# A change to a kernel

A Trainium2 kernel in raw Bass. Each change is traced through the code before it is run; then its result is given, and at the end why.

## The inputs

The reference program's inputs, by name, type and shape:

~~~text
x: float32 [4, 1024, 512]
ctx_1024: float32 [4, 64, 512]
fside_Bx16xSxS2_0: float32 [4, 16, 1024, 64]
L0_xattn_wq: float32 [512, 1024]
L0_xattn_bq: float32 [1024]
L0_xattn_wk: float32 [512, 1024]
L0_xattn_bk: float32 [1024]
L0_xattn_wv: float32 [512, 1024]
L0_xattn_bv: float32 [1024]
L0_xattn_wo: float32 [1024, 512]
L0_xattn_bo: float32 [512]
L0_xattn_ln_g: float32 [512]
L0_xattn_ln_b: float32 [512]
L1_xattn_ln1_g: float32 [512]
L1_xattn_ln1_b: float32 [512]
L1_xattn_ln2_g: float32 [512]
L1_xattn_ln2_b: float32 [512]
L1_xattn_ln3_g: float32 [512]
L1_xattn_ln3_b: float32 [512]
L1_xattn_a1_wq: float32 [512, 512]
L1_xattn_a1_wk: float32 [512, 512]
L1_xattn_a1_wv: float32 [512, 512]
L1_xattn_a1_wo: float32 [512, 512]
L1_xattn_a1_bo: float32 [512]
L1_xattn_a2_wq: float32 [512, 512]
L1_xattn_a2_wk: float32 [512, 512]
L1_xattn_a2_wv: float32 [512, 512]
L1_xattn_a2_wo: float32 [512, 512]
L1_xattn_a2_bo: float32 [512]
L1_xattn_ff_w1: float32 [512, 4096]
L1_xattn_ff_b1: float32 [4096]
L1_xattn_ff_w2: float32 [2048, 512]
L1_xattn_ff_b2: float32 [512]
L1_xattn_d_q1: float32 [1]
L1_xattn_d_k1: float32 [1]
L1_xattn_d_v1: float32 [1]
L1_xattn_d_w1: float32 [1]
L1_xattn_d_q2: float32 [1]
L1_xattn_d_k2: float32 [1]
L1_xattn_d_v2: float32 [1]
L1_xattn_d_w2: float32 [1]
~~~

## The kernel

This version passes the check below. Parts that the changes do not touch are left out, as marked.

~~~python
from contextlib import ExitStack
import concourse.bass as bass
from concourse import mybir
F32 = mybir.dt.float32
F32R = mybir.dt.float32r
BF16 = mybir.dt.bfloat16
FP16 = mybir.dt.float16
ALU = mybir.AluOpType
ACT = mybir.ActivationFunctionType
AX = mybir.AxisListType.X
P = 128
B, S, D = 4, 1024, 512
SC = 64
H = 16
DK0, DH = 64, 32
CH = 512
NC = S // CH
NT = CH // P
KT = D // P
PAIRS = H // 2
HG = H // 4
FF = 2048
FT = FF // P
KEYT = S // P
UNITS = HG * NT * 4
CHUNKS = B * NC
STEPS0 = 2 * NT
ROUND = 12582912.0
HALF = 1024.0
EPS0, EPS1 = 1e-6, 1e-5
Q_LOW, Q_HIGH = -128.0, 127.0
W_HIGH = 255.0
F_ORDER = ("g0", "a0", "g1", "d0", "a1", "g2", "d1", "a2", "g3", "d2", "a3", "d3")
F_STEPS = [(g[0], int(g[1]), i) for g in F_ORDER for i in range(4)]
F_AT = {step: k for k, step in enumerate(F_STEPS)}
NF = len(F_STEPS)
PIECES = 2 * len(F_ORDER)
F_RING = 3
PIECE_END = [4 * (v // 2) + (3 if F_ORDER[v // 2][0] == "d" else 2 * (v % 2) + 1) for v in range(PIECES)]
LAG_T = 5
A_SLOTS = 18
A_TAIL = 12
S_SLOTS = UNITS + LAG_T + 2
M_SLOTS = 23
class Plan:
    def __init__(self, ends, late=range(0)):
        self.ends = ends
        self.late = late
def host_quarters(in_A, in_S, m_slots):
# ... lines 50 to 56 stand in the diff
    for s in range(M_SLOTS):
        ends.append(first + 4 * in_S + 4 * sum(1 for m in m_slots if m <= s))
# ... lines 59 to 65 stand in the diff
def host_plan(n):
    return FROM_A if begins_in_A(n) else FROM_S
def steps_ending(plan, i):
    if not 0 <= i < len(plan.ends):
        return range(0)
    return range(plan.ends[i - 1] // 4 if i else 0, plan.ends[i] // 4)
LAG_HIGH, LAG_LOW, LAG_KEEP = 2, 3, 4
def steps_due(plan, lag, i):
    def ended(i):
        last = max(j - (lag if j in plan.late else 1) for j in range(i - lag, i + 1))
        last = min(last, len(plan.ends) - 1)
        return plan.ends[last] // 4 if last >= 0 else 0
    return range(ended(i - 1), ended(i))
def pieces_due(plan, lag, i):
    return [v + F_RING for k in steps_due(plan, lag, i) for v in range(PIECES - F_RING) if PIECE_END[v] == k]
def piece_order():
    slot, nth, last, count, latest = {}, {}, {}, [0] * 4, [None] * 4
# ... lines 83 to 89 stand in the diff
            slot[n, v], nth[n, v], last[n, v] = i, count[i], latest[i]
            latest[i] = (n, v)
    return slot, nth, last, {key: after for after, key in last.items() if key is not None}
MIXED = ("M0", "N0", "M1", "N1")
FIRST = [(0, "q1"), (0, "k1"), (0, "v1")]
def split_on_chip(key):
    return key[1] in MIXED or key in FIRST
def block_order():
    order, slot = [], {}
    for b in range(B):
        first = [(NC * b + c, name) for c in range(NC) for name in ("M0", "N0", "M1", "N1", "q1", "k1", "v1")]
        later = [(NC * b + c, name) for c in range(NC) for name in ("o1", "q2", "o2")]
        for i, key in enumerate(first):
            slot[key] = (1, 0, 2)[i % 3]
        for key in later:
            slot[key] = 1 if key[1] == "q2" else 0
        order += first + later
    landed, count = {}, [0] * 3
    for key in order:
        count[slot[key]] += 16 if split_on_chip(key) else 32
        landed[key] = count[slot[key]]
    return order, slot, landed
BLOCKS, SLOT, LANDED = block_order()
PIECE_SLOT, PIECE_NTH, PIECE_LAST, PIECE_NEXT = piece_order()
KEPT = {"q1": 0, "k1": 1, "v1": 2, "o1": 3, "q2": 4, "o2": 5}
PREP = ["o1", "q2", "o2"]
PREP_IN = {0: ["o1"], 1: ["q2", "o2"]}
def mixed_row(key):
    n, name = key
    return (0 if name[0] == "M" else 8) + B * int(name[1]) + n // NC
def occupant_before(key):
    same = [k for k in BLOCKS[:BLOCKS.index(key)] if SLOT[k] == SLOT[key]]
    return same[-1] if same else None
def bank_fills():
    first = [("ctxT", i) for i in range(2)] + [("k0", q) for q in range(4)]
    first += [("wqT", m) for m in range(PAIRS)] + [("crow", q, h) for q in range(4) for h in range(2)]
    first += [("M", 0, j, q, h) for j in range(KT) for q in range(2) for h in range(2)] + [("v0", q) for q in range(4)]
    first += [("M", 1, j, q, h) for j in range(KT) for q in range(2) for h in range(2)]
    first += [("N", m, g, h) for m in range(PAIRS) for g in range(2) for h in range(2)]
    first += [("k2", i) for i in range(2)] + [("v2", i) for i in range(2)]
    fills = [(*key, n % 8) for n, key in enumerate(first)]
    for b in range(B):
        for n in range(NC * b, NC * b + NC):
            fills += [("xT", n, k, 2 + k) for k in range(KT)]
            for i in range(STEPS0):
                fills += [("s0", n, i, 0), ("p0T", n, i, 1)]
            fills += [("o0", n, t, 2 + t) for t in range(NT)]
            fills += [("h1T", n, k, k) for k in range(KT)]
            fills += [("q1", n, m, (4, 5, 0, 1)[m]) for m in range(HG)]
            fills += [("k1", n, m, 2 + m) for m in range(HG)]
            fills += [("v1", n, t, t) for t in range(NT)]
        for n in range(NC * b, NC * b + NC):
            fills += [("s1", n, u, 2 * ((u + n) % 2)) for u in range(UNITS)]
            fills += [("p1T", n, u, 4) for u in range(UNITS)]
            fills += [("a1", n, hg, 5) for hg in range(HG)]
            fills += [("o1", n, t, t % 2) for t in range(NT)]
            fills += [("h2T", n, k, 2 + k) for k in range(KT)]
            fills += [("q2", n, m, m) for m in range(HG)]
            for t in range(NT):
                fills += [("s2", n, t, (4, 2)[t % 2]), ("p2T", n, t, 0), ("a2", n, t, 1)]
            fills += [("o2", n, t, (4, 5, 2, 3)[t]) for t in range(NT)]
            fills += [("h3T", n, k, ((0, 1, 4, 5), (4, 5, 0, 1))[n % NC][k]) for k in range(KT)]
    for n in range(CHUNKS):
        fills += [("f", n, k, 6 + k % 2) for k in range(NF)]
    place, count = {}, [0] * 8
    for *key, bank in fills:
        place[tuple(key)] = (bank, count[bank])
        count[bank] += 1
    return place
FILL = bank_fills()
ORDER = {key: n for n, key in enumerate(FILL)}
EARLY_CONSTS = ("L0_xattn_bk", "L0_xattn_bq", "L0_xattn_bv")
N_CONST = 6 + 7 + 8
SPLITS = ["k0a", "k0b", "v0a", "v0b", "o0a", "o0b", "k2", "v2"]
RAWS = ["k0a", "k0b", "q0a", "q0b", "v0a", "v0b", "o0a", "o0b", "k2", "v2"]
N_RAW = 3
SPLIT_END = {"k0a": ("k0", 1), "k0b": ("k0", 3), "v0a": ("v0", 1), "v0b": ("v0", 3), "o0a": ("N", 3, 1, 1),
             "o0b": ("N", 7, 1, 1), "k2": ("k2", 1), "v2": ("v2", 1)}
GROUPS = [("M", half, j) for half in range(2) for j in range(KT)] + [("N", m) for m in range(PAIRS)]
GROUP_DMAS = {"M": 1, "N": 4}
# ... lines 170 to 176 left out
def build(nc, a, out):
    ctx = ExitStack()
    with ctx:
# ... lines 180 to 241 left out
        q1.append(sb("q1_odd", [P, HG, CH], BF16))
        k1.append(sb("k1_odd", [P, HG, CH], BF16))
# ... lines 244 to 257 left out
        (_, mixed2) = scope([("pad_mixed2", [P, 4, 512], F32), ("mixed2", [P, 4, 512], F32)])
        fw_hi, fw_lo = [], []
        unsplit = scope([(f"unsplit{i}", [P, 1024], F32) for i in range(2 * F_RING)])[1::2]
        for i in range(F_RING):
            fw_hi.append(sb(f"fw_hi{i}", [P, 1024], F32R))
            fw_lo.append(sb(f"fw_lo{i}", [P, 1024], F32R))
        fw_hi.append(fourth[0])
        fw_lo.append(fourth[1])
# ... lines 266 to 364 left out
        def wait_filled(eng, key):
            i, n = FILL[key]
            eng.wait_ge(filled[i], n + 1)
# ... lines 368 to 392 left out
        def first_in_S(n):
            return NC * A_SLOTS if begins_in_A(n - 1) else 0
# ... lines 395 to 419 left out
        def _(sp):
# ... lines 421 to 465 left out
            for name in ("q0b", "v0a", "v0b", "o0a", "o0b"):
                load_raw(name)
            wait_emptied(sp, ("crow", 3, 1))
            sp.dma_start(crows.rearrange("b p n -> p b n"), crow_all[:]).then_inc(small_stored.sem, 16)
            for j in range(KT):
                store_rows_M(0, j)
            load_raw("k2")
            for j in range(KT):
                store_rows_M(1, j)
            load_raw("v2")
            for m in range(4):
                store_rows_N(m)
            for m in range(4, PAIRS):
                store_rows_N(m)
            sp.wait_ge(kv2_rounded.sem, kv2_rounded.at(("k2", 1)))
            sp.dma_start(k2s, k2q[:]).then_inc(small_stored.sem, 16)
            sp.wait_ge(kv2_rounded.sem, kv2_rounded.at(("v2", 1)))
            sp.dma_start(v2s.rearrange("(g p) d -> p g d", p=P), v2q[:]).then_inc(small_stored.sem, 16)
            for i in range(STAGED):
                wait_group_stored(sp, len(GROUPS) - STAGED + i)
            sp.wait_ge(small_stored.sem, small_stored.at("v2s"))
            def load_block(key):
                n, name = key
                last = occupant_before(key)
                if last is not None:
                    wait_block_used(sp, last)
                if last in FIRST:
                    sp.wait_ge(block_kept[last], 32)
                if name == "q2":
                    wait_filled(sp, ("a1", n, HG - 1))
                if SLOT[key] == 2 and n >= NC:
                    wait_filled(sp, ("f", NC * (n // NC) - 2, NF - 1))
                if name in PREP:
                    wait_prep_kept(sp, name)
                s = SLOT[key]
                if name in MIXED:
                    sp.dma_start(w_mixed[s][:].rearrange("p k n -> p (k n)"), mixed[mixed_row(key)]).then_inc(w_loaded[s], 16)
                elif key in FIRST:
                    sp.dma_start(w_mixed[s][:], source(name)).then_inc(w_loaded[s], 16)
                else:
                    sp.dma_start(flat(w_hi[s]), kept[KEPT[name], 0]).then_inc(w_loaded[s], 16)
                    sp.dma_start(flat(w_lo[s]), kept[KEPT[name], 1]).then_inc(w_loaded[s], 16)
            def keep_block(key):
                s = SLOT[key]
                sp.wait_ge(block_lo_done.sem, block_lo_done.at((*key, 3)))
                sp.dma_start(kept[KEPT[key[1]], 0], flat(w_hi[s])).then_inc(block_kept[key], 16)
                sp.dma_start(kept[KEPT[key[1]], 1], flat(w_lo[s])).then_inc(block_kept[key], 16)
            def load_piece(n, v):
                r = PIECE_SLOT[n, v]
                if PIECE_LAST[n, v] is not None:
                    before, piece = PIECE_LAST[n, v]
                    wait_filled(sp, ("f", before, PIECE_END[piece]))
                if n == 0:
                    if v >= F_RING:
                        wait_piece_kept(sp, v - F_RING)
                    w, row, col = SOURCE[F_ORDER[v // 2]]
                    if F_ORDER[v // 2][0] == "d":
                        src = a[w][row + 256 * (v % 2):row + 256 * (v % 2) + 256, :]
                    else:
                        src = a[w][:, col + 256 * (v % 2):col + 256 * (v % 2) + 256]
                    n_cols = src.shape[1]
                    sp.dma_start(unsplit[r][:].rearrange("p (k n) -> p k n", n=n_cols),
                                 src.rearrange("(k p) n -> p k n", p=P)).then_inc(raw_piece_loaded[r].sem, 16)
                    return
                if r == F_RING:
                    wait_filled(sp, ("a1", n, HG - 1))
                if n == 1 and v >= PIECES - F_RING:
                    wait_piece_kept(sp, v)
                sp.dma_start(fw_hi[r][:].bitcast(F32), pieces[v, 0]).then_inc(f_loaded[r], 16)
                sp.dma_start(fw_lo[r][:].bitcast(F32), pieces[v, 1]).then_inc(f_loaded[r], 16)
            def keep_piece(v):
                r = PIECE_SLOT[0, v]
                sp.wait_ge(piece_lo_done.sem, piece_lo_done.at(v))
                sp.dma_start(pieces[v, 0], fw_hi[r][:].bitcast(F32)).then_inc(piece_kept[r].sem, 16)
                sp.dma_start(pieces[v, 1], fw_lo[r][:].bitcast(F32)).then_inc(piece_kept[r].sem, 16)
            def feed(n, plan, i):
                if n == 0:
                    for v in pieces_due(plan, LAG_KEEP, i):
                        keep_piece(v)
                for k in steps_ending(plan, i):
# ... lines 546 to 552 stand in the diff
                if n >= 3:
                    sp.wait_ge(out_stored[i].sem, out_stored[i].at(n - 3))
                b, c = divmod(n, NC)
                sp.dma_start(x[:, i * NT:i * NT + NT, :],
                             a["x"][b, c * CH:(c + 1) * CH, :].rearrange("(t p) d -> p t d", p=P)).then_inc(x_loaded[i].sem, 16)
            def load_fbias(n, i):
                number = n * STEPS0 + i
                b, c = divmod(n, NC)
                half, t = divmod(i, NT)
                if i >= 3:
                    wait_emptied(sp, ("s0", n, i - 3))
                elif c > 0:
                    wait_emptied(sp, ("s0", n - 1, i - 3 + STEPS0))
                elif n > 0:
                    wait_filled(sp, ("a2", n - 1, NT - 1))
                q = c * CH + t * P
                sp.dma_start(fbias[number % 3][:], a["fside"][b, 8 * half:8 * half + 8, q:q + P, :].rearrange("h p s -> p h s")
                             ).then_inc(fbias_loaded[number % 3], 16)
            def load_batch(b):
                if b > 0:
                    wait_filled(sp, ("a2", NC * b - 1, NT - 1))
                sp.dma_start(crow[:], crows[b]).then_inc(batch_loaded.sem, 16)
                for h in range(4):
                    sp.dma_start(k2[32 * h:32 * h + 32, :, SC * h:SC * h + SC], k2s[32 * h:32 * h + 32, :, b * SC:b * SC + SC]
                                 ).then_inc(batch_loaded.sem, 16)
                for h in range(2):
                    src = v2s[b * SC:b * SC + SC, :].rearrange("s (m h d) -> h s m d", h=2, d=DH)[h]
                    sp.dma_start(v2[64 * h:64 * h + 64, :, DH * h:DH * h + DH], src).then_inc(batch_loaded.sem, 16)
            def load_prep(name):
                p = PREP.index(name)
                if p > 0:
                    sp.wait_ge(prep_lo_done.sem, prep_lo_done.at(PREP[p - 1]))
                sp.dma_start(prep_raw[:], source(name)).then_inc(prep_loaded.sem, 16)
            def keep_prep(name):
                sp.wait_ge(prep_lo_done.sem, prep_lo_done.at(name))
                for part, t in enumerate((prep_hi, prep_lo)):
                    sp.dma_start(kept[KEPT[name], part], flat(t)).then_inc(prep_kept, 16)
            def cross(n):
                b, c = divmod(n, NC)
                if n == 0:
                    load_x(0)
                    load_block((0, "M0"))
                    load_batch(0)
                    for i in range(3):
                        load_fbias(n, i)
                    load_block((0, "N0"))
                    load_block((0, "M1"))
                if c == 0:
                    load_x(n + 1)
                if n < NC:
                    load_prep(PREP_IN[n][0])
                for i in range(3, 7):
                    load_fbias(n, i)
                load_block((n, "N1"))
                load_fbias(n, 7)
                load_block((n, "q1"))
                load_block((n, "k1"))
                load_block((n, "v1"))
                if n == 0:
                    for key in FIRST:
                        keep_block(key)
                if n < NC:
                    keep_prep(PREP_IN[n][0])
                    if n == 1:
                        load_prep(PREP_IN[n][1])
                else:
                    for s in range(A_SLOTS):
                        feed(NC * b - 1, FROM_A, A_SLOTS * c + s)
                if c == 0:
                    for i in range(3):
                        load_fbias(n + 1, i)
                    load_block((n + 1, "M0"))
                    load_block((n + 1, "N0"))
# ... lines 626 to 632 stand in the diff
                if c == NC - 1:
                    wait_block_used(sp, (n, "k1"))
                    sp.wait_ge(rounded.sem, rounded.at(("q1", n, 3)))
                    turn_queries(n - 1)
            def turn_queries(n):
                for h in range(2):
                    sp.dma_start(q1_turned[64 * h:64 * h + 64, :, :], q1[n % NC][64 - 64 * h:128 - 64 * h, :, :]
                                 ).then_inc(q1_turned_loaded.sem, 16)
            def self_attention(n):
                load_block((n, "o1"))
                for s in range(S_SLOTS):
                    if s == 8 and n % NC == NC - 1 and n + 1 < CHUNKS:
                        load_x(n + 1)
                    if n >= 1:
                        feed(n - 1, host_plan(n - 1), first_in_S(n) + s)
                load_block((n, "q2"))
            def middle(n):
                last_of_batch = n % NC == NC - 1
                if n == 0:
                    for v in range(F_RING):
                        load_piece(0, v)
                for s in range(M_SLOTS):
                    if n >= 1:
                        feed(n - 1, host_plan(n - 1), first_in_M(n) + s)
                    if s == 2 and begins_in_A(n):
                        load_piece(n, 0)
                    if n == 0 and s == 8:
                        for v in range(F_RING):
                            keep_piece(v)
                    if s == 4:
                        load_block((n, "o2"))
                    if s == 12 and not last_of_batch:
                        wait_block_used(sp, (n, "q2"))
                        turn_queries(n + 1)
                    if s == 10 and last_of_batch and n + 1 < CHUNKS:
                        load_block((n + 1, "M0"))
                    if s == 18 and last_of_batch and n + 1 < CHUNKS:
                        load_batch(n // NC + 1)
                        for i in range(3):
                            load_fbias(n + 1, i)
                    if s == 19 and last_of_batch and n + 1 < CHUNKS:
                        load_block((n + 1, "N0"))
                if n >= 1:
                    store_out(n - 1)
                if last_of_batch and n + 1 < CHUNKS:
                    load_block((n + 1, "M1"))
            def store_out(n):
                b, c = divmod(n, NC)
                wait_emptied(sp, ("f", n, NF - 2))
                wait_emptied(sp, ("f", n, NF - 1))
                sp.dma_start(out[b, c * CH:(c + 1) * CH, :].rearrange("(t p) d -> p t d", p=P),
                             x[:, n % 3 * NT:n % 3 * NT + NT, :]).then_inc(out_stored[n % 3].sem, 16)
            for b in range(B):
                for n in range(NC * b, NC * b + NC):
                    cross(n)
                for n in range(NC * b, NC * b + NC):
                    self_attention(n)
                    middle(n)
            for k in range(NF):
                feed(CHUNKS - 1, ALONE, k)
            store_out(CHUNKS - 1)
            for n in range(CHUNKS - 3, CHUNKS):
                sp.wait_ge(out_stored[n % 3].sem, out_stored[n % 3].at(n))
        @block.gpsimd
        def _(pool):
            pool.memset(ident[:], 0.0).then_inc(ident_ready, 1)
            pool.memset(mhalf[:], -0.5).then_inc(ident_ready, 1)
            pool.wait_ge(ident_ready, 2)
            pool.affine_select(out=ident[:], in_=ident[:], compare_op=ALU.not_equal, fill=1.0, base=0,
                               pattern=[[-1, P]], channel_multiplier=1).then_inc(ident_ready, 1)
            for i, name in enumerate(SPLITS):
                pool.wait_ge(split_hi_done.sem, split_hi_done.at(name))
                r = RAWS.index(name) % N_RAW
                pool.tensor_tensor(ps_lo[i % 2][:], raw[r][:], ps_hi[i % 2][:].bitcast(F32), ALU.subtract
                                   ).then_inc(split_done.sem, 1)
            def prep_low(name):
                pool.wait_ge(prep_hi_done.sem, prep_hi_done.at(name))
                pool.tensor_tensor(prep_lo[:], prep_raw[:], prep_hi[:].bitcast(F32), ALU.subtract
                                   ).then_inc(prep_lo_done.sem, 1)
            def block_low(key, ks):
# ... lines 713 to 736 left out
            def cross(n):
                def host(s):
                    if n >= NC:
                        feed(NC * (n // NC) - 1, FROM_A, A_SLOTS * (n % NC) + s)
# ... lines 741 to 769 left out
                host(A_TAIL - 1)
                for t in range(NT):
# ... lines 772 to 775 left out
                    host(A_TAIL + t)
                host(A_TAIL + NT)
                host(A_TAIL + NT + 1)
# ... lines 779 to 870 left out
        def _(act):
# ... lines 872 to 999 left out
            def cross(n):
                def host(s):
                    if n >= NC:
                        feed(NC * (n // NC) - 1, FROM_A, A_SLOTS * (n % NC) + s)
# ... lines 1004 to 1032 left out
                for s in range(A_TAIL - 1, A_TAIL + NT):
                    host(s)
                norm_T("h1T", n, "L1_xattn_ln1_g", "L1_xattn_ln1_b", ht_hi)
                host(A_TAIL + NT)
                host(A_TAIL + NT + 1)
# ... lines 1038 to 1104 left out
        def _(dve):
# ... lines 1106 to 1212 left out
            def residual_variance(kind, j, n, t, eps):
                residual((kind, n, t), xs(n, t))
                wait_emptied(dve, (kind, n, t))
                variance(j, n, t, eps)
            def normalise(j, n, t):
                dve.wait_ge(rstd_ready.sem, rstd_ready.at((j, n, t)))
                dve.tensor_scalar(z[:, t, :], xs(n, t), mv[:, t, 0:1], rstd[:, t:t + 1],
                                  ALU.subtract, ALU.mult).then_inc(z_ready.sem, 1)
            def low_T(kind, n, hi, lo):
                for k in range(KT):
                    key = (kind, n, k)
                    dve.wait_ge(hi_done.sem, hi_done.at(key))
                    emptied_bank(lo_part(lo[:, k, :], bank(bank_of(key)), hi[:, k, :]), key)
            def feed(n, plan, i):
                for k in steps_due(plan, 1, i):
                    kind, j, m = F_STEPS[k]
                    key = ("f", n, k)
                    if kind == "a":
                        dve.wait_ge(gelu_done.sem, gelu_done.at((n, j)))
                        wait_filled(dve, key)
                        emptied_bank(dve.scalar_tensor_tensor(gate[:, m, :], bank(bank_of(key)),
                                                              cols["L1_xattn_ff_b1"][:, 4 * j + m:4 * j + m + 1],
                                                              gate[:, m, :], ALU.add, ALU.mult), key)
                    if kind == "d":
                        if j == 0 and m == 0:
                            dve.wait_ge(bias_added.sem, bias_added.at(("ff_b2", n)))
                        residual(key, xs(n, m))
            def cross(n):
                def host(s):
                    if n >= NC:
                        feed(NC * (n // NC) - 1, FROM_A, A_SLOTS * (n % NC) + s)
                host(0)
                for k in range(KT):
                    key = ("xT", n, k)
                    dve.wait_ge(xhi_done.sem, xhi_done.at((n, k)))
                    emptied_bank(lo_part(ht_lo[:, k, :], bank(bank_of(key)), ht_hi[:, k, :]), key)
                for i in range(STEPS0 + 2):
                    if i < STEPS0:
                        number = n * STEPS0 + i
                        key = ("s0", n, i)
                        e = e0[i % 4][:]
                        dve.wait_ge(fbias_ready.sem, fbias_ready.at((n, i)))
                        wait_filled(dve, key)
                        emptied_bank(dve.scalar_tensor_tensor(e.rearrange("p h s -> p (h s)"),
                                                              fbias[number % 3][:].rearrange("p h s -> p (h s)"), 2.0,
                                                              bank(0), ALU.mult, ALU.add), key)
                        wait_emptied(dve, key)
                        link(dve.tensor_reduce(mx[i % 2][:, 0:8], e, AX, ALU.max))
                        landed()
                        top = mx[i % 2][:, 0:8].rearrange("p (g o) -> p g o", o=1).broadcast_to((P, 8, SC))
                        dve.tensor_tensor(e, e, top, ALU.subtract).then_inc(s0_ready.sem, 1)
                    m = i - 1
                    if 0 <= m < STEPS0:
                        dve.wait_ge(e0_done.sem, e0_done.at((n, m)))
                        if m >= 2:
                            dve.wait_ge(p0_ready.sem, p0_ready.at((n, m - 2)))
                        link(dve.tensor_reduce(rs[m % 2][:, 0:8], e0[m % 4][:], AX, ALU.add))
                        landed()
                        dve.reciprocal(rr[m % 2][:, 0:8], rs[m % 2][:, 0:8]).then_inc(sum0_ready.sem, 1)
                    m = i - 2
                    if m >= 0:
                        dve.wait_ge(phi_done.sem, phi_done.at((n, m)))
                        emptied_bank(lo_part(p0_lo[m % 2][:], bank(1), p0_hi[m % 2][:]), ("p0T", n, m))
                    host(1 + i)
                host(A_TAIL - 1)
                dve.wait_ge(bias_added.sem, bias_added.at(("bo", n)))
                for t in range(NT):
                    host(A_TAIL + t)
                    residual_variance("o0", 0, n, t, EPS0)
                    if t >= 1:
                        normalise(1, n, t - 1)
                    xt = xs(n, t)
                    dve.wait_ge(rstd_ready.sem, rstd_ready.at((0, n, t)))
                    link(dve.scalar_tensor_tensor(xt, xt, mv[:, t, 0:1], rows["L0_xattn_ln_g"][:], ALU.subtract, ALU.mult))
                    landed()
                    link(dve.scalar_tensor_tensor(xt, xt, rstd[:, t:t + 1], rows["L0_xattn_ln_b"][:], ALU.mult, ALU.add))
                    landed()
                    variance(1, n, t, EPS1)
                normalise(1, n, NT - 1)
                low_T("h1T", n, ht_hi, ht_lo)
# ... lines 1293 to 1299 stand in the diff
                    if n % NC == 0:
                        quantise(("k1", n, m), k1[n % NC][:, m, :])
                    else:
                        quantise_turned(("k1", n, m), k1[n % NC][:, m, :])
                for t in range(NT):
                    quantise(("v1", n, t), v1[:, n % NC * NT + t, :])
            def weighted_low(n, hg):
                key = ("a1", n, hg)
                dve.wait_ge(hi_done.sem, hi_done.at(key))
                emptied_bank(lo_part(ht_lo[:, hg, :], bank(bank_of(key)), ht_hi[:, hg, :]), key)
            def self_attention(n):
                for s in range(S_SLOTS):
                    if s < UNITS:
                        wait_filled(dve, ("s1", n, s))
                        i = bank_of(("s1", n, s))
                        dve.tensor_reduce(mx1[:, s % 4:s % 4 + 1], psum[:, i:i + 2, :].rearrange("p i n -> p (i n)"),
                                          AX, ALU.max).then_inc(maxed1.sem, 1)
                    if s >= 2 and s % 2 == 0 and s <= UNITS:
                        g = s // 2 - 1
                        at = slice(2 * (g % 4), 2 * (g % 4) + 2)
                        wait_emptied(dve, ("s1", n, 2 * g + 1))
                        link(dve.tensor_scalar(den1[:, at], sum1[:, at], delta[:, 3:4], None, ALU.mult))
                        landed()
                        dve.reciprocal(rec1[:, at], den1[:, at]).then_inc(rec_ready.sem, 1)
                    u = s - LAG_T
                    if 0 <= u < UNITS:
                        key = ("p1T", n, u)
                        wait_filled(dve, key)
                        if u % 4 == 0 and u >= 8:
                            g = u // 4 - 2
                            if g % 4 == 3:
                                wait_filled(dve, ("a1", n, g // 4))
                            else:
                                dve.wait_ge(w1T_used.sem, w1T_used.at((n, g)))
                        emptied_bank(dve.tensor_scalar(w1T[u % 8][:].rearrange("p k q -> p (k q)"),
                                                       bank(bank_of(key)).bitcast(FP16), -HALF, W_HIGH, ALU.add, ALU.min), key)
                    hg, at = divmod(s - LAG_T - 19, 16)
                    if hg >= 0 and at == 0:
                        weighted_low(n, hg)
                    if n >= 1:
                        feed(n - 1, host_plan(n - 1), first_in_S(n) + s)
                weighted_low(n, HG - 1)
            def middle(n):
                def host(s):
                    if n >= 1:
                        feed(n - 1, host_plan(n - 1), first_in_M(n) + s)
                dve.wait_ge(bias_added.sem, bias_added.at(("a1_bo", n)))
                for s in range(NT + 2):
                    host(s)
                    if s < NT:
                        residual_variance("o1", 2, n, s, EPS1)
                    if 1 <= s <= NT:
                        normalise(2, n, s - 1)
                for m in range(HG):
                    host(NT + 2 + m)
                    if m == 0:
                        low_T("h2T", n, ht_hi, ht_lo)
                    quantise(("q2", n, m), q2T[:, m, :])
                for s in range(2 * NT + 1):
                    host(2 * NT + 2 + s)
                    if s < NT:
                        key = ("s2", n, s)
                        i = bank_of(key)
                        wait_filled(dve, key)
                        sc = psum[:, i:i + 2, :].rearrange("p i (h s) -> p (i h) s", s=SC)
                        link(dve.tensor_reduce(mx[s % 2][:], sc, AX, ALU.max))
                        landed()
                        top = mx[s % 2][:].rearrange("p (h o) -> p h o", o=1).broadcast_to((P, H, SC))
                        emptied_bank(dve.tensor_tensor(e2[s][:], sc, top, ALU.subtract), key)
                    t = s - 1
                    if 0 <= t < NT:
                        dve.wait_ge(e2_done.sem, e2_done.at((n, t)))
                        link(dve.tensor_reduce(rs[t][:], e2[t][:], AX, ALU.add))
                        landed()
                        link(dve.tensor_scalar(rs[t][:], rs[t][:], delta[:, 7:8], None, ALU.mult))
                        landed()
                        dve.reciprocal(rr[t][:], rs[t][:]).then_inc(sum2_ready.sem, 1)
                    t = s - 3
                    if 0 <= t < NT:
                        key = ("p2T", n, t)
# ... lines 1380 to 1409 left out
        def _(pe):
# ... lines 1411 to 1563 left out
            def feed(n, plan, i):
                for quarter in range(plan.ends[i - 1] if i else 0, plan.ends[i]):
# ... lines 1566 to 1599 left out
            def cross(n):
                def host(s):
                    if n >= NC:
                        feed(NC * (n // NC) - 1, FROM_A, A_SLOTS * (n % NC) + s)
# ... lines 1604 to 1642 left out
                for t in range(NT):
                    host(A_TAIL + t)
# ... lines 1645 to 1800 left out
~~~

## The check

Each version is built for the chip and then run in the instruction-level simulator with its race detector on. The run must end, and the outputs must be finite and agree with the reference within bounds. A version can fail by a data race, a semaphore race, a deadlock, NaN or inf, wrong values, a read of memory that it has not written, or a refusal by the build. The simulator fills memory that was never written with NaN and refuses most reads of bytes that still belong to an earlier tile.

## Change 1, to the kernel above

~~~diff
--- before.py
+++ after.py
@@ -50,7 +50,7 @@
     ends = []
     for c in range(NC if in_A else 0):
         for s in range(A_SLOTS):
-            ends.append(4 * in_A * c + (4 if s < A_TAIL else (12, 19, 26, 32)[min(s - A_TAIL, 3)]))
+            ends.append(4 * in_A * c + (4 if s < A_TAIL else (7, 10, 13, 16)[min(s - A_TAIL, 3)]))
     first, start = 4 * NC * in_A, len(ends)
     for s in range(S_SLOTS):
         ends.append(min(first + 4 * in_S, first + 4 * in_S * (s + 1) // (S_SLOTS - 1)))
@@ -59,7 +59,8 @@
     assert ends[-1] == 4 * NF
     return Plan(ends, range(start, start + S_SLOTS))
 FROM_S = host_quarters(0, 28, [s for s in range(M_SLOTS) if s not in (16, 21, 22)])
-FROM_A = host_quarters(8, 18, (0, 1, 2, 3, 4, 6, 10, 11, 12, 13, 15, 17, 19, 21))
+IN_A = 4
+FROM_A = host_quarters(IN_A, 24, (0, 1, 2, 3, 4, 6, 8, 10, 11, 12, 12, 13, 15, 17, 19, 21))
 ALONE = Plan([4 * (k + 1) for k in range(NF)])
 def begins_in_A(n):
     return n % NC == NC - 1 and n < CHUNKS - 1
@@ -83,7 +84,7 @@
     for n in range(CHUNKS):
         for v in range(PIECES):
             if begins_in_A(n):
-                i = (3, 2)[v % 2] if v < 8 else (v - 8) % 3
+                i = (3, 2)[v % 2] if v < IN_A else (v - IN_A) % 3
             else:
                 i = (v + 1) % 3
             count[i] += n > 0
@@ -546,7 +547,7 @@
                     for v in range(PIECES):
                         after = PIECE_NEXT.get((n, v))
                         if PIECE_END[v] == k and after is not None:
-                            if not (begins_in_A(after[0]) and after[1] in (0, 8, 9)):
+                            if not (begins_in_A(after[0]) and after[1] in (0, IN_A, IN_A + 1)):
                                 load_piece(*after)
             def load_x(n):
                 i = n % 3
@@ -626,7 +627,7 @@
                     load_block((n + 1, "M1"))
                 elif n > NC:
                     wait_filled(sp, ("q1", n, 3))
-                    for v in (8, 9):
+                    for v in (IN_A, IN_A + 1):
                         load_piece(NC * b - 1, v)
                 if n == 1:
                     keep_prep(PREP_IN[n][1])
@@ -1293,7 +1294,7 @@
                 host(A_TAIL + NT)
                 host(A_TAIL + NT + 1)
                 if n % NC == NC - 1 and n > NC:
-                    wait_filled(dve, ("f", NC * (n // NC) - 1, PIECE_END[6]))
+                    wait_filled(dve, ("f", NC * (n // NC) - 1, PIECE_END[IN_A - 2]))
                 for m in range(HG):
                     quantise(("q1", n, m), q1[n % NC][:, m, :])
                 for m in range(HG):
~~~

### Trace

1. Hunks in order.
 - `host_quarters`: the A tail quarters go from (12, 19, 26, 32) to (7, 10, 13, 16).
 - `IN_A = 4`, with `FROM_A` = 4 steps per cross chunk, 24 in S, and 16 entries for M in which 12 occurs twice.
 - `piece_order`: the split point 8 becomes `IN_A`. This moves the ring slots 0..3 of `fw_hi`/`fw_lo` and the counts behind `f_loaded`.
 - SP `feed`: the exempt pieces become (0, 4, 5).
 - SP `cross`: pieces 4 and 5 are loaded by hand after q1.
 - DVE `cross`: the wait before the q1 `quantise` is on `PIECE_END[2]`.

2. Does the plan end at `4 * NF`? F_ORDER has 12 groups of 4, so NF = 48 and the end must be 192. A gives 2 × 16 = 32. S adds 96, making 128; `32 + 96*(s+1)//70` reaches it at s = 69 of 71. The M tuple has 16 entries, 64 quarters, making 192. The count uses `sum(1 for m in m_slots if m <= s)`, so the doubled 12 counts twice. The assert holds.

3. Which steps fall where?
 - Cross c=0: step 0 ends at slot 0, steps 1, 2, 3 at slots 13, 14, 15 (quarters 10, 13, 16).
 - Cross c=1: step 4 ends at slot 0 (20), steps 5, 6, 7 at slots 13, 14, 15 (26, 29, 32).
 - A therefore holds g0 and a0, steps 0-7. The chunk border is at quarter 16, so no step is split over it.

4. Is `IN_A`, a step count per chunk, also right as a piece count? Steps 0-7 use two steps per g or a piece, hence pieces 0..3: `PIECE_END` = 1, 3, 5, 7. Formerly 16 steps were g0, a0, g1, d0, pieces 0..7. So `v < IN_A` names exactly the pieces consumed in A; the equality is numerical but true here.

5. Ring by hand for chunk 1. Chunk 0 ends with v21 in slot 1, v22 in slot 2, v23 in slot 0.
 - Chunk 1: v0 slot 3, v1 slot 2, v2 slot 3, v3 slot 2, v4 slot 0, v5 slot 1, v6 slot 2, v7 slot 0.
 - v1 follows (0,22) and v3 follows v1, both through `feed`. v2 follows v0 on step 1; v6 follows v3 on step 7. v7 follows v4 on step 9, in S.
 - v0 comes from `if s == 2 and begins_in_A(n)`. v4 and v5 are exempt in `feed` and loaded by the loop after q1.
 Every piece is loaded exactly once, and `load_piece` waits on `PIECE_LAST`.

6. Can slots 0 and 1 be filled too early? `SLOT[key] == 2 and n >= NC` waits for the previous chunk's last f step, which indicates that weight slot 2 shares space with them. In `block_order`, c=1 puts N0 and q1 in slot 2 and k1, v1 in slots 1 and 0; q1 is the last user. `wait_filled(sp, ("q1", n, 3))` precedes the loads of v4 and v5, and no other piece of that chunk reaches slot 0 or 1 before S. Some of the allocation lines are left out; the printed waits fit this reading.

7. Slot 3 against q1. The last slot-3 piece is v2, ending at step 5, and DVE waits for `PIECE_END[IN_A - 2]` = `PIECE_END[2]` = 5. PE completes that step at slot 13, before DVE reaches the q1 phase. The next slot-3 load is (3, 0), whose `PIECE_LAST` is (1, 2), and it also waits on `a1`. The wait names the right piece.

8. The end of the ring moves: v21 sits in slot 2, v22 in 0, v23 in 1. The next chunk uses (v+1)%3: v0 in 1, v1 in 2, v2 in 0. `feed` issues v1 after step 43, then v2 and v0 after step 47, an order of 1, 2, 0. Could piece 0 arrive behind a blocked load? Both last loads wait only on step 47, and that chunk's f starts in the next self-attention phase. No cycle forms.

9. Cross queue dependencies. Step 4 is an "a" step now processed by DVE at `host(1 + i)`, i=0 of c=1. It needs `gelu_done` for g0, whose steps ended at c=0 slot 15, and f4, which PE issues at slot 0. Piece 2 was issued by SP in c=0 after step 1. In the tail, PE slot 14 begins step 7 (quarter 28), which needs bank 7 emptied of step 5 by DVE at `host(A_TAIL + 2)`, run before o0's t=2 residual. The old tail began step 6 at quarter 24 in the very slot where step 4 ended, a tighter demand. ACT, Pool and PE bodies are partly left out, so their exact order is not checked.

10. A/S and S/M borders. DVE drains step 7 at slot 16. At the S/M border step 31 (a2) ends at S slot 69, DVE handles it at slot 70, and the lagged duties fall at M slot 0, since `steps_due` takes lag 1 for a slot outside `late`. g3's step 32 follows at M slot 0 on PE, and its consumer comes at slot 1. d2's step 36 is at M slot 4, after those duties.

11. The doubled M slot 12. M places 32-36 at slots 0-4, 37 at 6, 38 at 8, 39 at 10, 40 at 11, 41 and 42 at 12, 43 at 13, 44 at 15. Steps 41 and 42 use banks 7 and 6. Step 42 needs 40 emptied; DVE does it at `host(12)`, issued before s2's third tile. Step 43 needs 41, which DVE drains at `host(13)`. Two steps in one slot also occurred in the old A tail (4 to 12 quarters). v21, for step 42, follows v18, which ends at 39, and SP issues it at slot 10. Of the f steps, SP's slot 12 waits on 41 only.

12. Bounds and memory: no buffer is added or resized, and `PIECE_NTH` is recomputed from the same table that drives the loads. Chunk 0 keeps its plan and slots, so the raw loads and `keep_piece` are unchanged.

13. Weighing: no fault found. The riskiest access is the load of pieces 4 and 5 into ring slots 0 and 1 after cross c=1, closed by `wait_filled(sp, ("q1", n, 3))` with the `PIECE_LAST` wait. Next is q1 over slot 3, closed by the wait on step 5. Remaining risk is a deadlock in the left-out PE, ACT or Pool order. The forecast is a pass.

Verdict before the run: it passes the check (chance of passing: 82 in 100).

### Result

The version passed the check. It also gave the right result on a Trainium2 chip.

## Why change 1 passed

A near version failed with a data race:

~~~text
RaceCondition: Single-core race (core 0)
WRITE(mixed2) without proper synchronization with prior op WRITE(fw_lo1) that updates f_loaded1 to 32, but this WRITE only waited on f_loaded1 >= 0. Both are SDMA packets (numbered per (queue, engine) ring, over the whole run, in the order their producers registered them): prior is packets on HWDGE queue of SP (qSPDynamicHW) engines 0,1,2,3,4,5,6,7,8,9,10,11,12,13,14,15 (#228 on engine 0); current is packets on HWDGE queue of SP (qSPDynamicHW) engines 0,1,2,3,4,5,6,7,8,9,10,11,12,13,14,15 (#245 on engine 0): same ring (engine 0), but no packet from #228 up to (not including) #245 carries DMB o [cut]
[cut]
~~~

From that version to this one:

~~~diff
--- before.py
+++ after.py
@@ -548,5 +548,5 @@
                         after = PIECE_NEXT.get((n, v))
                         if PIECE_END[v] == k and after is not None:
-                            if not (begins_in_A(after[0]) and after[1] in (0, 8, 9)):
+                            if not (begins_in_A(after[0]) and after[1] in (0, IN_A, IN_A + 1)):
                                 load_piece(*after)
             def load_x(n):
~~~

The easiest place to break was the early refill of ring slots 0 and 1. For chunk 1, `piece_order` puts piece 4 in slot 0 after `(0, 23)` and piece 5 in slot 1 after `(0, 21)`. `feed` would therefore issue them when steps 47 and 43 of chunk 0 end, during `middle(1)`. `after[1] in (0, IN_A, IN_A + 1)` suppresses that, and `cross(3)` loads both after `wait_filled(sp, ("q1", n, 3))`, past the last slot-2 block.

The near version still exempted 8 and 9. Piece 5 is the first counted load of slot 1, so its two DMAs bring `f_loaded1` to 32, as the message says. The later WRITE(mixed2) is likely `load_block((2, "M1"))`: M1 of chunk 2 has SLOT 2 and is issued at the end of `middle(1)`. Its extra wait is on `NC * (n // NC) - 2`, chunk 0's last f step, and nothing waits on `f_loaded1`. Both are DMAs on SP's queue. The Trainium skill's DMA page says the same queue does not order their writes; a completion semaphore must.

By the code, that version would also load pieces 4 and 5 twice and never 8 and 9 of chunk 1 (not run).

The trace in hindsight. The forecast was right. Steps 5 and 6 decided it: pieces 4 and 5 are exempt in `feed` and loaded once after q1, which is the place the near version broke. Step 6 is false in one phrase: "waits for the previous chunk's last f step". For n = 2 and n = 3 the code gives chunk 0, not chunk 1 or 2. The wait therefore does not cover chunk 1's pieces, and the exemption itself carries the guard. The counts of 192 quarters, `PIECE_END[2]` = 5 and M slots 12 for steps 41 and 42 recount correctly. Step 6 rested on allocation lines that are partly left out; the message now shows that mixed2 and fw_lo1 conflict. Steps 9 and 13 left the PE, ACT and Pool order open, and the passing run settles that for the simulator.

To carry over. When a ring's split point moves, check that every list naming deferred pieces moves with it, so that a piece whose buffer shares memory with another tile is issued only by the guarded load; two DMAs on one queue do not order their writes.
